# Relative attention: how the sync engine paces the query-part loads from the packed DRAM scratch into q6

A Trainium2 kernel in raw Bass, reviewed for correctness before it was run.

## The reference

~~~python
import numpy as np
import jax
import jax.numpy as jnp
def _softmax(x, axis=-1):
    return jax.nn.softmax(x, axis=axis)
def _gelu(x):
    return jax.nn.gelu(x, approximate=True)
def _silu(x):
    return jax.nn.silu(x)
def _sigmoid(x):
    return jax.nn.sigmoid(x)
def _layernorm(x, axis=-1, eps=1e-05):
    m = jnp.mean(x, axis=axis, keepdims=True)
    v = jnp.var(x, axis=axis, keepdims=True)
    return (x - m) / jnp.sqrt(v + eps)
def _scatter_add(tgt, idx, src, axis=0):
    return tgt.at[idx].add(src)
def _segment_sum(src, seg, n):
    return jax.ops.segment_sum(src, seg, n)
kernel_name = 'mk_flamingo_gated_d2_seqx_r4_8c0df9'
def setup_inputs(seed: int=0):
    np.random.seed(seed)
    _w = jnp.asarray
    def _rec_inputs():
        import jax
        import jax.numpy as jnp
        _rk = jax.random.key(seed)
        x = -0.0002928 + 1 * jax.random.normal(jax.random.fold_in(_rk, 1), (16, 256, 256), jnp.float32)
        _lenS = 256 - jax.random.randint(jax.random.fold_in(_rk, 7), (16,), 0, max(1, 256 // 4) + 1, jnp.int32)
        _lenS2 = 256 - jax.random.randint(jax.random.fold_in(_rk, 8), (16,), 0, max(1, 256 // 4) + 1, jnp.int32)
        _ctx_1024P = jax.random.normal(jax.random.fold_in(_rk, 11), (16, 16, 256), jnp.float32)
        _ctx_1024c = jax.random.dirichlet(jax.random.fold_in(_rk, 511), 0.3 * jnp.ones((16,), jnp.float32), (16, 256))
        _ctx_1024t = jnp.einsum('bsk,bkd->bsd', _ctx_1024c, _ctx_1024P)
        _ctx_1024t = _ctx_1024t * jax.lax.rsqrt(jnp.mean(jnp.square(_ctx_1024t)) + 1e-12) * 0.953939
        ctx_1024 = -1.39393e-06 + 0.999914 * (_ctx_1024t + 0.3 * jax.random.normal(jax.random.fold_in(_rk, 611), (16, 256, 256), jnp.float32))
        _g = jax.random.normal(jax.random.fold_in(_rk, 9001), (2, 2), jnp.float32)
        _g = jnp.sign(_g) * jnp.maximum(jnp.abs(_g), 1.0) + (_g == 0) * 1.0
        g_xattn = _g[0]
        g_ffn = _g[1]
        return (x, ctx_1024, g_xattn, g_ffn)
    x, ctx_1024, g_xattn, g_ffn = _rec_inputs()
    def _L0_xattn_setup():
        import jax, jax.numpy as jnp
        import numpy as np
        D_MODEL = 256
        NUM_HEADS = 16
        B, S = (2, 512)
        key = jax.random.key(seed)
        ks = jax.random.split(key, 11)
        scale = 1.0 / np.sqrt(D_MODEL)
        inp = {'q': jax.random.normal(ks[0], (B, S, D_MODEL), jnp.float32), 'k': jax.random.normal(ks[1], (B, S, D_MODEL), jnp.float32), 'v': jax.random.normal(ks[2], (B, S, D_MODEL), jnp.float32), 'w_q': jax.random.normal(ks[3], (D_MODEL, D_MODEL), jnp.float32) * scale, 'b_q': jax.random.normal(ks[4], (D_MODEL,), jnp.float32) * 0.01, 'w_k': jax.random.normal(ks[5], (D_MODEL, D_MODEL), jnp.float32) * scale, 'b_k': jax.random.normal(ks[6], (D_MODEL,), jnp.float32) * 0.01, 'w_v': jax.random.normal(ks[7], (D_MODEL, D_MODEL), jnp.float32) * scale, 'b_v': jax.random.normal(ks[8], (D_MODEL,), jnp.float32) * 0.01, 'w_o': jax.random.normal(ks[9], (D_MODEL, D_MODEL), jnp.float32) * scale, 'b_o': jax.random.normal(ks[10], (D_MODEL,), jnp.float32) * 0.01}
        return inp
    _L0_xattn_all = _L0_xattn_setup()
    _L0_xattn_in = {k: v for k, v in _L0_xattn_all.items() if k in ('w_q', 'b_q', 'w_k', 'b_k', 'w_v', 'b_v', 'w_o', 'b_o')}
    del _L0_xattn_all
    def _L0_ffn_setup():
        import jax, jax.numpy as jnp
        import numpy as np
        EPS = 1e-05
        def _quantize(W):
            gamma = jnp.mean(jnp.abs(W))
            return jnp.clip(jnp.round(W / (gamma + EPS)), -1.0, 1.0)
        key = jax.random.key(seed)
        k_x, k_w1, k_b1, k_w2, k_b2 = jax.random.split(key, 5)
        n_embd = 256
        d_ff = 4 * n_embd
        B, S = (4, 1024)
        bound1 = 1.0 / np.sqrt(n_embd)
        bound2 = 1.0 / np.sqrt(d_ff)
        x = jax.random.normal(k_x, (B, S, n_embd), dtype=jnp.float32)
        W1 = jax.random.uniform(k_w1, (d_ff, n_embd), jnp.float32, -bound1, bound1)
        b1 = jax.random.uniform(k_b1, (d_ff,), jnp.float32, -bound1, bound1)
        W2 = jax.random.uniform(k_w2, (n_embd, d_ff), jnp.float32, -bound2, bound2)
        b2 = jax.random.uniform(k_b2, (n_embd,), jnp.float32, -bound2, bound2)
        return {'x': x, 'W1': W1, 'b1': b1, 'W2': W2, 'b2': b2}
    _L0_ffn_all = _L0_ffn_setup()
    _L0_ffn_in = {k: v for k, v in _L0_ffn_all.items() if k in ('W1', 'b1', 'W2', 'b2')}
    del _L0_ffn_all
    def _L1_xattn_setup():
        import jax, jax.numpy as jnp
        import numpy as np
        N_HEADS = 16
        def _rel_emb(table, len_q, len_k):
            P = (table.shape[0] - 1) // 2
            rel = jnp.arange(len_k)[None, :] - jnp.arange(len_q)[:, None]
            idx = jnp.clip(rel, -P, P) + P
            return table[idx]
        key = jax.random.key(seed)
        ks = jax.random.split(key, 13)
        B, S, E = (2, 512, 256)
        P = 128
        d = E // N_HEADS
        s = 0.02
        return {'q': jax.random.normal(ks[0], (B, S, E), jnp.float32), 'k': jax.random.normal(ks[1], (B, S, E), jnp.float32), 'v': jax.random.normal(ks[2], (B, S, E), jnp.float32), 'Wq': jax.random.normal(ks[3], (E, E), jnp.float32) * s, 'bq': jnp.zeros((E,), jnp.float32), 'Wk': jax.random.normal(ks[4], (E, E), jnp.float32) * s, 'bk': jnp.zeros((E,), jnp.float32), 'Wv': jax.random.normal(ks[5], (E, E), jnp.float32) * s, 'bv': jnp.zeros((E,), jnp.float32), 'Wo': jax.random.normal(ks[6], (E, E), jnp.float32) * s, 'bo': jnp.zeros((E,), jnp.float32), 'rk_table': jax.random.normal(ks[7], (2 * P + 1, d), jnp.float32) * s, 'rv_table': jax.random.normal(ks[8], (2 * P + 1, d), jnp.float32) * s}
    _L1_xattn_all = _L1_xattn_setup()
    _L1_xattn_in = {k: v for k, v in _L1_xattn_all.items() if k in ('Wq', 'bq', 'Wk', 'bk', 'Wv', 'bv', 'Wo', 'bo', 'rk_table', 'rv_table')}
    del _L1_xattn_all
    def _L1_ffn_setup():
        import jax, jax.numpy as jnp
        import numpy as np
        B, S, H = (4, 256, 256)
        I = 128
        E = 64
        K = 8
        C = 256
        NS = 1
        key = jax.random.key(seed)
        ks = jax.random.split(key, 8)
        def w(k, shape, fan_in):
            return jax.random.normal(k, shape, jnp.float32) / np.float32(np.sqrt(fan_in))
        return {'hidden_states': jax.random.normal(ks[0], (B, S, H), jnp.float32), 'gate_w': w(ks[1], (E, H), H), 'shared_wg': w(ks[2], (I * NS, H), H), 'shared_wu': w(ks[3], (I * NS, H), H), 'shared_wd': w(ks[4], (H, I * NS), I * NS), 'expert_wg': w(ks[5], (E, I, H), H), 'expert_wu': w(ks[6], (E, I, H), H), 'expert_wd': w(ks[7], (E, H, I), I)}
    _L1_ffn_all = _L1_ffn_setup()
    _L1_ffn_in = {k: v for k, v in _L1_ffn_all.items() if k in ('gate_w', 'shared_wg', 'shared_wu', 'shared_wd', 'expert_wg', 'expert_wu', 'expert_wd')}
    del _L1_ffn_all
    return {'x': x, 'ctx_1024': ctx_1024, 'g_xattn': g_xattn, 'g_ffn': g_ffn, 'L0_xattn_w_q': _L0_xattn_in['w_q'], 'L0_xattn_b_q': _L0_xattn_in['b_q'], 'L0_xattn_w_k': _L0_xattn_in['w_k'], 'L0_xattn_b_k': _L0_xattn_in['b_k'], 'L0_xattn_w_v': _L0_xattn_in['w_v'], 'L0_xattn_b_v': _L0_xattn_in['b_v'], 'L0_xattn_w_o': _L0_xattn_in['w_o'], 'L0_xattn_b_o': _L0_xattn_in['b_o'], 'L0_ffn_W1': _L0_ffn_in['W1'], 'L0_ffn_b1': _L0_ffn_in['b1'], 'L0_ffn_W2': _L0_ffn_in['W2'], 'L0_ffn_b2': _L0_ffn_in['b2'], 'L1_xattn_Wq': _L1_xattn_in['Wq'], 'L1_xattn_bq': _L1_xattn_in['bq'], 'L1_xattn_Wk': _L1_xattn_in['Wk'], 'L1_xattn_bk': _L1_xattn_in['bk'], 'L1_xattn_Wv': _L1_xattn_in['Wv'], 'L1_xattn_bv': _L1_xattn_in['bv'], 'L1_xattn_Wo': _L1_xattn_in['Wo'], 'L1_xattn_bo': _L1_xattn_in['bo'], 'L1_xattn_rk_table': _L1_xattn_in['rk_table'], 'L1_xattn_rv_table': _L1_xattn_in['rv_table'], 'L1_ffn_gate_w': _L1_ffn_in['gate_w'], 'L1_ffn_shared_wg': _L1_ffn_in['shared_wg'], 'L1_ffn_shared_wu': _L1_ffn_in['shared_wu'], 'L1_ffn_shared_wd': _L1_ffn_in['shared_wd'], 'L1_ffn_expert_wg': _L1_ffn_in['expert_wg'], 'L1_ffn_expert_wu': _L1_ffn_in['expert_wu'], 'L1_ffn_expert_wd': _L1_ffn_in['expert_wd']}
def reference(x, ctx_1024, g_xattn, g_ffn, L0_xattn_w_q, L0_xattn_b_q, L0_xattn_w_k, L0_xattn_b_k, L0_xattn_w_v, L0_xattn_b_v, L0_xattn_w_o, L0_xattn_b_o, L0_ffn_W1, L0_ffn_b1, L0_ffn_W2, L0_ffn_b2, L1_xattn_Wq, L1_xattn_bq, L1_xattn_Wk, L1_xattn_bk, L1_xattn_Wv, L1_xattn_bv, L1_xattn_Wo, L1_xattn_bo, L1_xattn_rk_table, L1_xattn_rv_table, L1_ffn_gate_w, L1_ffn_shared_wg, L1_ffn_shared_wu, L1_ffn_shared_wd, L1_ffn_expert_wg, L1_ffn_expert_wu, L1_ffn_expert_wd):
    import jax
    import jax.numpy as jnp
    def _L0_xattn_ref(q, k, v, w_q, b_q, w_k, b_k, w_v, b_v, w_o, b_o):
        import jax, jax.numpy as jnp
        import numpy as np
        D_MODEL = 256
        NUM_HEADS = 16
        B, S = (2, 512)
        Bq, Sq, D = q.shape
        H = NUM_HEADS
        dh = D // H
        query = q @ w_q + b_q
        key = k @ w_k + b_k
        value = v @ w_v + b_v
        query = query.reshape(Bq, Sq, H, dh).transpose(0, 2, 1, 3)
        key = key.reshape(Bq, -1, H, dh).transpose(0, 2, 1, 3)
        value = value.reshape(Bq, -1, H, dh).transpose(0, 2, 1, 3)
        scores = jnp.einsum('bhqd,bhkd->bhqk', query, key)
        causal_mask = jnp.triu(jnp.ones((Sq, Sq), dtype=bool), k=1)
        scores = jnp.where(causal_mask[None, None], -jnp.inf, scores)
        attn = jax.nn.softmax(scores, axis=-1)
        data = jnp.einsum('bhqk,bhkd->bhqd', attn, value)
        data = data.transpose(1, 0, 2, 3).reshape(Bq, Sq, -1)
        return data @ w_o + b_o
    def _L0_ffn_ref(x, W1, b1, W2, b2):
        import jax, jax.numpy as jnp
        import numpy as np
        EPS = 1e-05
        def _quantize(W):
            gamma = jnp.mean(jnp.abs(W))
            return jnp.clip(jnp.round(W / (gamma + EPS)), -1.0, 1.0)
        Wq1 = _quantize(W1)
        Wq2 = _quantize(W2)
        h = jax.nn.relu(jnp.einsum('bsd,fd->bsf', x, Wq1) + b1)
        out = jnp.einsum('bsf,df->bsd', h, Wq2) + b2
        return out
    def _L1_xattn_ref(q, k, v, Wq, bq, Wk, bk, Wv, bv, Wo, bo, rk_table, rv_table):
        import jax, jax.numpy as jnp
        import numpy as np
        N_HEADS = 16
        def _rel_emb(table, len_q, len_k):
            P = (table.shape[0] - 1) // 2
            rel = jnp.arange(len_k)[None, :] - jnp.arange(len_q)[:, None]
            idx = jnp.clip(rel, -P, P) + P
            return table[idx]
        B, Sq, E = q.shape
        Sk = k.shape[1]
        H = N_HEADS
        d = E // H
        scale = jnp.sqrt(jnp.asarray(d, q.dtype))
        qh = (q @ Wq.T + bq).reshape(B, Sq, H, d).transpose(0, 2, 1, 3)
        kh = (k @ Wk.T + bk).reshape(B, Sk, H, d).transpose(0, 2, 1, 3)
        vh = (v @ Wv.T + bv).reshape(B, Sk, H, d).transpose(0, 2, 1, 3)
        qk = jnp.einsum('bhqd,bhkd->bhqk', qh, kh)
        r_k = _rel_emb(rk_table, Sq, Sk)
        q_rk = jnp.einsum('bhqd,qkd->bhqk', qh, r_k)
        attn = jax.nn.softmax((qk + q_rk) / scale, axis=-1)
        w1 = jnp.einsum('bhqk,bhkd->bhqd', attn, vh)
        r_v = _rel_emb(rv_table, Sq, Sk)
        w2 = jnp.einsum('bhqk,qkd->bhqd', attn, r_v)
        out = (w1 + w2).transpose(0, 2, 1, 3).reshape(B, Sq, E)
        return out @ Wo.T + bo
    def _L1_ffn_ref(hidden_states, gate_w, shared_wg, shared_wu, shared_wd, expert_wg, expert_wu, expert_wd):
        import jax, jax.numpy as jnp
        import numpy as np
        B, S, H = (4, 256, 256)
        I = 128
        E = 64
        K = 8
        C = 256
        NS = 1
        b, s, h = hidden_states.shape
        x = hidden_states.reshape(-1, h)
        T = x.shape[0]
        shared = jax.nn.silu(x @ shared_wg.T) * (x @ shared_wu.T) @ shared_wd.T
        scores = jax.nn.sigmoid(x @ gate_w.T)
        topw, topi = jax.lax.top_k(scores, K)
        topw = topw / topw.sum(-1, keepdims=True)
        e_flat = topi.reshape(-1)
        N = e_flat.shape[0]
        order = jnp.argsort(e_flat)
        sorted_e = e_flat[order]
        seg_start = jnp.searchsorted(sorted_e, jnp.arange(E))
        pos_sorted = (jnp.arange(N) - seg_start[sorted_e]).astype(jnp.int32)
        pos = jnp.zeros(N, jnp.int32).at[order].set(pos_sorted)
        tok = jnp.repeat(jnp.arange(T), K)
        xin = x[tok]
        buf = jnp.zeros((E, C, h), x.dtype).at[e_flat, pos].set(xin, mode='drop')
        g = jax.nn.silu(jnp.einsum('ech,eih->eci', buf, expert_wg))
        u = jnp.einsum('ech,eih->eci', buf, expert_wu)
        out_buf = jnp.einsum('eci,ehi->ech', g * u, expert_wd)
        rows = out_buf[e_flat, pos]
        routed = (rows.reshape(T, K, h) * topw[..., None]).sum(1)
        return (shared + routed).reshape(b, s, h)
    x = x + jnp.tanh(g_xattn[0]) * _L0_xattn_ref(_layernorm(x, axis=-1), ctx_1024, ctx_1024, L0_xattn_w_q, L0_xattn_b_q, L0_xattn_w_k, L0_xattn_b_k, L0_xattn_w_v, L0_xattn_b_v, L0_xattn_w_o, L0_xattn_b_o)
    x = x + jnp.tanh(g_ffn[0]) * _L0_ffn_ref(_layernorm(x, axis=-1), L0_ffn_W1, L0_ffn_b1, L0_ffn_W2, L0_ffn_b2)
    x = x + jnp.tanh(g_xattn[1]) * _L1_xattn_ref(_layernorm(x, axis=-1), ctx_1024, ctx_1024, L1_xattn_Wq, L1_xattn_bq, L1_xattn_Wk, L1_xattn_bk, L1_xattn_Wv, L1_xattn_bv, L1_xattn_Wo, L1_xattn_bo, L1_xattn_rk_table, L1_xattn_rv_table)
    x = x + jnp.tanh(g_ffn[1]) * _L1_ffn_ref(_layernorm(x, axis=-1), L1_ffn_gate_w, L1_ffn_shared_wg, L1_ffn_shared_wu, L1_ffn_shared_wd, L1_ffn_expert_wg, L1_ffn_expert_wu, L1_ffn_expert_wd)
    return x
_drawn_inputs = setup_inputs
def setup_inputs(seed=0):
    import zlib
    import numpy as np
    out = dict(_drawn_inputs(seed))
    spreads = {'g_ffn': (-1.0, 0.6),
     'L1_xattn_bq': (0.0, 0.8),
     'L1_xattn_bk': (0.0, 0.8),
     'L1_xattn_bv': (0.0, 0.8),
     'L1_xattn_bo': (0.0, 0.8)}
    factors = {'L0_xattn_b_q': 8.0,
     'L0_xattn_b_k': 8.0,
     'L0_xattn_b_v': 8.0,
     'L0_xattn_b_o': 8.0,
     'L0_ffn_b1': 8.0,
     'L0_ffn_b2': 8.0,
     'L1_xattn_Wq': 8.0,
     'L1_xattn_Wk': 8.0,
     'L1_xattn_Wv': 8.0,
     'L1_xattn_Wo': 8.0,
     'L1_xattn_rk_table': 8.0,
     'L1_xattn_rv_table': 8.0,
     'L1_ffn_gate_w': 8.0,
     'L1_ffn_shared_wg': 8.0,
     'L1_ffn_shared_wu': 8.0,
     'L1_ffn_shared_wd': 8.0,
     'L1_ffn_expert_wg': 8.0,
     'L1_ffn_expert_wu': 8.0,
     'L1_ffn_expert_wd': 8.0}
    for name, (base, spread) in spreads.items():
        noise = np.random.default_rng([zlib.crc32(name.encode()), seed]).standard_normal(out[name].shape)
        drawn = base * np.exp(spread * noise) if base else spread * noise
        out[name] = jnp.asarray(drawn.astype(out[name].dtype))
    for name, factor in factors.items():
        out[name] = (out[name] * factor).astype(out[name].dtype)
    return out
~~~

## The kernel before

This version passed the check below.

Parts that the change does not touch are left out, as marked.

~~~python
from contextlib import ExitStack
import numpy as np
import concourse.bass as bass
from concourse import mybir
F32 = mybir.dt.float32
F32R = mybir.dt.float32r
BF16 = mybir.dt.bfloat16
U32 = mybir.dt.uint32
ALU = mybir.AluOpType
ACT = mybir.ActivationFunctionType
AX = mybir.AxisListType
P = 128
B, S, D = 16, 256, 256
H, DH = 16, 16
NT = S // P
ND = D // P
T = B * S
EPS = 1e-5
START = 5
NEG = -1e30
Q_PARTS, K_PARTS = (0, 0, 1, 0, 2, 1), (0, 1, 0, 2, 0, 1)
PR = len(Q_PARTS) * DH
# ... lines 23 to 37 left out
def causal_attention(nc, x, ctx, g_xattn, w_q, b_q, w_k, b_k, w_v, b_v, w_o, b_o, x1, parts, zmix):
    with ExitStack() as stack:
        sb = lambda name, shape, dt: stack.enter_context(nc.sbuf_tensor("a_" + name, shape, dt))
        pb = lambda name, shape, dt: stack.enter_context(nc.psum_tensor("a_" + name, shape, dt))
        sems = []
        def sem(name):
            sems.append(nc.alloc_semaphore("a_" + name))
# ... lines 45 to 61 left out
        KR = PR + 2
# ... lines 63 to 83 left out
        mid_ready, low_ready, v_ready = sem("mid_ready"), sem("low_ready"), sem("v_ready")
        packed_out, packed_q, packed_k = sem("packed_out"), sem("packed_q"), sem("packed_k")
        scored, maxed, max_turned = sem("scored"), sem("maxed"), sem("max_turned")
        shift_ready, shift_set = sem("shift_ready"), sem("shift_set")
# ... lines 88 to 92 left out
        CT, XT, QK, V, FILLS = 0, 2, 4, 8, 9
        EARLY = 6
        TURN_Z, PRODUCT_Y = 6, 9
        CH = 12
# ... lines 97 to 99 left out
        NB = P // 32
# ... lines 101 to 106 left out
        HE = H // ND
# ... lines 108 to 119 left out
        def _(sp):
# ... lines 121 to 133 left out
            def step(b, par, front=True, load_next=True, mid=True, tail=True):
# ... lines 135 to 148 left out
                if front:
                    sp.wait_ge(packed_out, START + 96 * (b + 1) + 48)
                    for n in range(len(Q_PARTS)):
                        sp.dma_start(q6[1 - par][n * DH:(n + 1) * DH].rearrange("d (e h) t -> d e (h t)", e=ND),
                                     rows_of(parts[b + 1, Q_PARTS[n]])).then_inc(packed_q, 16)
                    pack_parts(b + 1, 1)
                    sp.wait_ge(packed_out, START + 96 * (b + 1) + 96)
# ... lines 156 to 331 left out
        def _(pe):
# ... lines 333 to 380 left out
            def step(b, par, front=True, load_next=True, mid=True, tail=True):
                for c in range(CH):
                    if mid:
                        t, n = (0, 4) if c < 4 else (1, 2)
                        h0, keys = (c * 4, P) if c < 4 else ((c - 4) * 2, S)
                        if c == 0:
                            pe.wait_ge(packed_q, START + 96 * b + 96)
                            pe.wait_ge(packed_k, START + 96 * b + 96)
                            pe.wait_ge(expd, START + b * CH)
# ... lines 390 to 456 left out
def ternary_ffn(nc, x1, g_ffn, w1, b1, w2, b2, x2, slots_in):
    F = w1.shape[1]
    NF = F // P
    G = 4
    R = T // (G * P)
    N = G * P
    with ExitStack() as stack:
        sb = lambda name, shape, dt: stack.enter_context(nc.sbuf_tensor("f_" + name, shape, dt))
        pb = lambda name, shape, dt: stack.enter_context(nc.psum_tensor("f_" + name, shape, dt))
        sems = []
        def sem(name):
            sems.append(stack.enter_context(nc.semaphore("f_" + name)))
# ... lines 469 to 484 left out
        NH = 4
# ... lines 486 to 600 left out
                for t in range(G):
                    if t == 2 and turn_next:
                        low_parts(r + 1)
                    dve.wait_ge(down_ready, START + r * G + t + 1)
                    dve.scalar_tensor_tensor(x_out[par][:, t, :], ps_out[t % 2][:, 0:D], tanh_g[:, 0:1], x_out[par][:, t, :],
                                             ALU.mult, ALU.add).then_inc(out_ready, 1)
            run(dve, step)
        @block.scalar
        def _(act):
            act.wait_ge(const_loaded, START + 16 * 5)
            act.activation(tanh_g[:], gate[:], ACT.Tanh).then_inc(tanh_ready, 1)
            def high_parts(r):
                for n in range(ND):
                    act.wait_ge(turned, START + r * ND + n + 1)
                    act.activation(xT_hi[:, n, :], ps_turn[n][:], ACT.Copy).then_inc(hi_copied, 1)
            high_parts(0)
            def step(pair, par, turn_next=True):
                r = 2 * pair + par
                for f in range(NF):
                    act.wait_ge(up_ready, START + r * NF + f + 1)
                    if f == 0:
                        act.wait_ge(down_ready, START + r * G)
                    act.activation(h_hi[:, f, :], ps_h[f % NH][:], ACT.Relu, bias=b1_col[:, f:f + 1]).then_inc(h_hi_ready, 1)
                if turn_next:
                    high_parts(r + 1)
            run(act, step)
        @block.tensor
        def _(pe):
            pe.wait_ge(summed, START + 2)
            pe.wait_ge(const_made, START + 4)
            pe.matmul(ps_out[0][:, 0:2], ones[:], sums[:], start=True, stop=True).then_inc(spread, 1)
            pe.wait_ge(weights_ready, START + 3)
            def turn(r):
                pe.wait_ge(xn_ready, START + r * G + G)
                pe.wait_ge(lo_copied, START + r * ND)
                for n in range(ND):
                    for t in range(G):
                        ins = pe.transpose(ps_turn[n][:, t * P:(t + 1) * P], xn[:, t, n * P:(n + 1) * P], ident[:])
                    ins.then_inc(turned, 1)
            turn(0)
            def step(pair, par, turn_next=True):
                r = 2 * pair + par
                pe.wait_ge(lo_copied, START + r * ND + ND)
                for f in range(NF):
                    if f >= NH:
                        pe.wait_ge(relu_ready, START + r * NF + f - NH + 1)
                    for e in range(ND):
                        for part in (xT_hi, xT_lo):
                            ins = pe.matmul(ps_h[f % NH][:], w1_q[:, e, f * P:(f + 1) * P], part[:, e, :],
                                            start=(e == 0 and part is xT_hi), stop=(e == ND - 1 and part is xT_lo))
                    ins.then_inc(up_ready, 1)
                pe.wait_ge(h_lo_ready, START + r * NF + NF)
                for t in range(G):
                    if t == 2 and turn_next:
                        turn(r + 1)
                    pe.wait_ge(out_ready, START + r * G + t - 1)
                    for f in range(NF):
                        for part in (h_hi, h_lo):
                            ins = pe.matmul(ps_out[t % 2][:, 0:D], part[:, f, t * P:(t + 1) * P], w2_q[:, f, :],
                                            start=(f == 0 and part is h_hi), stop=(f == NF - 1 and part is h_lo))
                    ins.then_inc(down_ready, 1)
            run(pe, step)
def relative_attention(nc, x2, ctx, g_xattn, w_q, b_q, w_k, b_k, w_v, b_v, w_o, b_o, rk_t, rv_table, x3, pack, rv_ext):
    NS = 2
    R = B // NS
    BH = NS * H
    NJ = 2 * S
    CLIP = (rk_t.shape[1] - 1) // 2
    LEFT = S - 1 - CLIP
    TAB = rk_t.shape[1]
    NW = 3 * P + 1
    Q_PARTS, K_PARTS = (0, 0, 0, 1, 1, 2), (0, 1, 2, 0, 1, 0)
    KEY_READS = ((0, 3), (3, 2), (5, 1))
    NR = len(KEY_READS)
    with ExitStack() as stack:
        sb = lambda name, shape, dt: stack.enter_context(nc.sbuf_tensor("r_" + name, shape, dt))
        pb = lambda name, shape, dt: stack.enter_context(nc.psum_tensor("r_" + name, shape, dt))
        sems = []
        def sem(name):
            sems.append(nc.alloc_semaphore("r_" + name))
            return sems[-1]
        ident, pick_row = sb("ident", [P, P], F32), sb("pick_row", [2 * BH, BH], BF16)
        neg_half = sb("neg_half", [P, NT], F32)
        wq, wk, wv, wo = (sb(n, [P, ND, D], F32) for n in ("wq", "wk", "wv", "wo"))
        wq_dh, wk_dh = sb("wq_dh", [P, ND, D], F32), sb("wk_dh", [P, ND, D], F32)
        bq, bk = sb("bq", [P, ND], F32), sb("bk", [P, ND], F32)
        bv, bo = sb("bv", [P, D], F32), sb("bo", [P, D], F32)
        gate, tanh_g = sb("gate", [P, 2], F32), sb("tanh_g", [P, 2], F32)
        rk6 = sb("rk6", [PR, NJ], BF16)
        rv = sb("rv", [P, NW * DH], F32)
        x_in, ctx_in = sb("x_in", [P, NT, D], F32), sb("ctx_in", [P, NT, D], F32)
        stats, moments, rstd = sb("stats", [P, NT, 6], F32), sb("moments", [P, NT, 2], F32), sb("rstd", [P, NT], F32)
        xT, cT = sb("xT", [P, ND, S], F32), sb("cT", [P, ND, S], F32)
        q_parts = [sb(f"q_{n}", [P, ND, S], BF16) for n in ("hi", "mid", "low")]
        k_parts = [sb(f"k_{n}", [P, ND, S], BF16) for n in ("hi", "mid", "low")]
        rest = [sb(f"rest{n}", [P, S], F32) for n in range(2)]
        q6, k6 = sb("q6", [PR, BH, S], BF16), sb("k6", [PR, BH, S], BF16)
        VC = DH + 1
        v_new, v_all = sb("v_new", [P, NT, BH, DH], F32), sb("v_all", [P, NT * BH * VC + 32 - VC], F32)
        v1 = v_all[:, 0:NT * BH * VC].rearrange("p (t h c) -> p t h c", t=NT, c=VC)
        score = [sb(f"score{t}", [P, NT, BH, P], F32) for t in range(NT)]
        row_max, shift = sb("row_max", [P, BH], F32), sb("shift", [2 * BH, P], BF16)
        w2_raw, w2 = sb("w2_raw", [P, BH, 32], F32), sb("w2", [P, BH // 4, P], F32)
        avT = sb("avT", [P, BH // 4, P], F32)
        rden, att = sb("rden", [P, BH], F32), sb("att", [P, BH, DH], F32)
        attT = att[:].rearrange("p h d -> p (h d)")
        x_out = sb("x_out", [P, NS, D], F32)
        key_max = [a[:].rearrange("p e t -> p (e t)") for a in (cT, xT)]
        rk_raw, rk_rest, rk_mid, rk_low = (score[1][0:PR, 0, 4 * n:4 * n + 4, :].rearrange("p h q -> p (h q)") for n in range(4))
        rk_mid, rk_low = (a.bitcast(BF16)[:, 0:NJ] for a in (rk_mid, rk_low))
        ps_proj = [pb(f"ps_proj{i}", [P, 512], F32) for i in range(2)]
        ps_s = [pb(f"ps_s{i}", [P, 512], F32) for i in range(2)]
        ps_t = [pb(f"ps_t{i}", [P, 512], F32) for i in range(2)]
        ps_b = [pb(f"ps_b{i}", [P, 512], F32) for i in range(2)]
        const_loaded, const_made, tanh_ready, folded = sem("const_loaded"), sem("const_made"), sem("tanh_ready"), sem("folded")
        bias_loaded = sem("bias_loaded")
        pool_step, dve_step, tick = sem("pool_step"), sem("dve_step"), sem("tick")
        table_out, table_set, rv_loaded = sem("table_out"), sem("table_set"), sem("rv_loaded")
        ctx_loaded, x_loaded, stats_done, moments_done = (sem(n) for n in ("ctx_loaded", "x_loaded", "stats_done", "moments_done"))
        var_ready, rstd_ready, xn_ready = sem("var_ready"), sem("rstd_ready"), sem("xn_ready")
        projected, inputs_copied, hi_ready, rest_ready = (sem(n) for n in ("projected", "inputs_copied", "hi_ready", "rest_ready"))
        mid_ready, low_ready = sem("mid_ready"), sem("low_ready")
        v_ready, v_placed, packed_out, packed_q, packed_k = (sem(n) for n in ("v_ready", "v_placed", "packed_out", "packed_q", "packed_k"))
        placed, place_copied, scored, added = sem("placed"), sem("place_copied"), sem("scored"), sem("added")
        key_maxed, turned, maxed, max_turned, shift_ready = (sem(n) for n in ("key_maxed", "turned", "maxed", "max_turned", "shift_ready"))
        spread, shifted, expd = sem("spread"), sem("shifted"), sem("expd")
        w2_done, w2_copied, w2_moved, av_done = (sem(n) for n in ("w2_done", "w2_copied", "w2_moved", "av_done"))
        av_copied, av_added, att_turned, inverted, att_ready = (sem(n) for n in ("av_copied", "av_added", "att_turned", "inverted", "att_ready"))
        z_turned, z_copied, res_loaded, base_ready = (sem(n) for n in ("z_turned", "z_copied", "res_loaded", "base_ready"))
        y_done, out_ready, out_written = sem("y_done"), sem("out_ready"), sem("out_written")
        CH = 16
        MC = 8
        CT, XT, QK, V, PER_BATCH = 0, 2, 4, 8, 9
        FILLS = NS * PER_BATCH
        def fill_at(c):
            if c < CH:
                return c - 2 if c >= 2 else None
            return CH - 2 + (c - CH) // 2 if c % 2 == 0 and c < CH + 8 else None
        NORM_1 = 9
        TAIL_SLOTS, TAIL_BANKS = ((8, 11, 14), (2, 6, 10)), (ps_b, ps_proj)
        block = stack.enter_context(nc.Block())
        x_rows = x2.rearrange("(i s) (t p) d -> i s p t d", s=NS, p=P)
        c_rows = ctx.rearrange("(i s) (t p) d -> i s p t d", s=NS, p=P)
        res_rows = x2.rearrange("(i s) (t p) d -> i t p s d", s=NS, p=P)
        o_rows = x3.rearrange("(i s) (t p) d -> i t p s d", s=NS, p=P)
        HE = H // ND
        by_dim = lambda a: a.rearrange("p t (e h d) -> p t e h d", e=ND, d=DH)
        by_head = lambda a: a.rearrange("p t (e d h) -> p t e h d", e=ND, d=DH)
        rows_of = lambda part: part.rearrange("s (e d h) t -> d s e (h t)", e=ND, d=DH)
        heads_of = lambda a: a.rearrange("d (s e h) t -> d s e (h t)", s=NS, e=ND)
        pack_i = pack.rearrange("(i s) n e t -> i (s n e t)", s=NS).rearrange("i (n s e t) -> i n s e t", n=6, s=NS, e=D)
        keys_i = pack.rearrange("(i s) n e t -> i (s n e t)", s=NS).rearrange("i (n d s e h t) -> i n d s e h t", n=6, d=DH, s=NS,
                                                                              e=ND, h=HE)
        key_rows = keys_i.rearrange("i n d s e h t -> i (n d) (s e h t)")
        def run(eng, step):
            step(-1, 1, back=False, tail=False)
            step(0, 0, tail=False, project_next=True)
            step(0, 1)
            with eng.Fori(1, R - 1) as i:
                step(i, 0, project_next=True)
                step(i, 1)
            step(R - 1, 0)
            step(R - 1, 1, front=False)
            step(R, 0, front=False, back=False)
        @block.sync
        def _(sp):
            for s in sems:
                sp.sem_inc(s, START)
            for dst, src in ((wq, w_q), (wk, w_k), (wv, w_v), (wo, w_o)):
                sp.dma_start(dst[:], src.rearrange("(t p) n -> p t n", p=P)).then_inc(const_loaded, 16)
            for dst, src in ((bv, b_v), (bo, b_o), (gate, g_xattn)):
                sp.dma_start(dst[:], src.partition_broadcast(P)).then_inc(const_loaded, 16)
            for n in range(PR // DH):
                sp.dma_start(rk_raw[n * DH:(n + 1) * DH, LEFT:LEFT + TAB], rk_t).then_inc(const_loaded, 16)
            sp.dma_start(rv_ext[0:LEFT], rv_table[0].partition_broadcast(LEFT)).then_inc(table_out, 16)
            sp.dma_start(rv_ext[LEFT:LEFT + TAB], rv_table).then_inc(table_out, 16)
            sp.dma_start(rv_ext[LEFT + TAB:], rv_table[TAB - 1].partition_broadcast(rv_ext.shape[0] - LEFT - TAB))\
                .then_inc(table_out, 16)
            def load(i, s):
                sp.wait_ge(projected, START + i * FILLS + (PER_BATCH * (s - 1) + QK))
                sp.dma_start(ctx_in[:], c_rows[i, s]).then_inc(ctx_loaded, 16)
                sp.dma_start(x_in[:], x_rows[i, s]).then_inc(x_loaded, 16)
            def pack_parts(i, s, k):
                for n, done in enumerate((hi_ready, mid_ready, low_ready)):
                    sp.wait_ge(done, START + i * 8 + s * 4 + 2 * k + 2)
                    if k == 0:
                        sp.dma_start(pack_i[i, n, s].rearrange("(e p) t -> p e t", p=P), q_parts[n][:]).then_inc(packed_out, 16)
                    else:
                        for e in range(ND):
                            sp.dma_start(keys_i[i, 3 + n, :, s, e], k_parts[n][:, e, :]).then_inc(packed_out, 16)
            def take_queries(i, first=False):
                sp.wait_ge(packed_out, START + i * 288 + 288)
                if not first:
                    sp.wait_ge(scored, START + i * (2 * CH))
                for n, part in enumerate(Q_PARTS):
                    sp.wait_ge(packed_q, START + 96 * i + 16 * n)
                    sp.dma_start(heads_of(q6[n * DH:(n + 1) * DH]), rows_of(pack_i[i, part])).then_inc(packed_q, 16)
            def take_keys(i, which):
                for r in which:
                    n, many = KEY_READS[r]
                    sp.wait_ge(packed_k, START + 16 * NR * i + 16 * r)
                    first = (3 + K_PARTS[n]) * DH
                    sp.dma_start(k6[n * DH:(n + many) * DH].rearrange("p h t -> p (h t)"),
                                 key_rows[i, first:first + many * DH]).then_inc(packed_k, 16)
            FIRST_KEYS, LAST_KEYS = range(0, 2), range(2, NR)
            sp.dma_start(ctx_in[:], c_rows[0, 0]).then_inc(ctx_loaded, 16)
            sp.dma_start(x_in[:], x_rows[0, 0]).then_inc(x_loaded, 16)
            sp.wait_ge(table_out, START + 48)
            sp.dma_start(rv[:], bass.AP(rv_ext.tensor, 0, [[DH, P], [1, NW * DH]])).then_inc(rv_loaded, 16)
            sp.wait_ge(folded, START + 10)
            for n, part in enumerate(K_PARTS):
                if part:
                    sp.dma_start(rk6[n * DH:(n + 1) * DH, :], (rk_mid, rk_low)[part - 1][n * DH:(n + 1) * DH, :])\
                        .then_inc(table_set, 16)
            load(0, 1)
            for s in range(NS):
                for k in range(2):
                    pack_parts(0, s, k)
            take_queries(0, first=True)
            take_keys(0, FIRST_KEYS)
            take_keys(0, LAST_KEYS)
            def step(i, t, front=True, back=True, tail=True, project_next=False):
                h = 2 * i + t
                if tail:
                    sp.wait_ge(out_written, START + 16 * (h - 1))
                    sp.dma_start(x_out[:], res_rows[i - 1 + t, 1 - t]).then_inc(res_loaded, 16)
                if project_next:
                    load(i + 1, 1)
                    for k in range(2):
                        pack_parts(i + 1, 0, k)
                if tail:
                    sp.wait_ge(out_ready, START + (h - 1) + 1)
                    sp.dma_start(o_rows[i - 1 + t, 1 - t], x_out[:]).then_inc(out_written, 16)
                if project_next:
                    for k in range(2):
                        pack_parts(i + 1, 1, k)
                    take_queries(i + 1)
                    take_keys(i + 1, FIRST_KEYS)
                if back:
                    sp.wait_ge(w2_copied, START + 2 * h + 2)
                    for j in range(4):
                        for q in range(4):
                            sp.dma_start(w2[32 * j:32 * j + DH, :, 32 * q:32 * q + 32],
                                         w2_raw[32 * q:32 * q + DH, :, :].rearrange("p (g j) q -> p g j q", j=4)[:, :, j, :])\
                                .then_inc(w2_moved, 16)
                if project_next:
                    take_keys(i + 1, LAST_KEYS)
            run(sp, step)
            sp.wait_ge(out_written, START + 16 * NT * R)
        @block.gpsimd
        def _(pool):
            pool.memset(ident[:], 0.0).then_inc(pool_step, 1)
            pool.wait_ge(pool_step, START + 1)
            pool.affine_select(out=ident[:], in_=ident[:], compare_op=ALU.not_equal, fill=1.0, base=0,
                               pattern=[[-1, P]], channel_multiplier=1).then_inc(const_made, 1)
            pool.memset(neg_half[:], -0.5).then_inc(const_made, 1)
            pool.memset(w2[:], 0.0).then_inc(const_made, 1)
            pool.memset(v_all[:], 0.0).then_inc(pool_step, 1)
            pool.wait_ge(pool_step, START + 2)
            pool.memset(v1[:, :, :, DH:DH + 1], 1.0).then_inc(const_made, 1)
            pool.wait_ge(const_made, START + 4)
            def invert(i, s):
                pool.wait_ge(var_ready, START + NS * i + s + 1)
                pool.tensor_tensor(rstd[:], moments[:, :, 1], neg_half[:], ALU.pow).then_inc(rstd_ready, 1)
            def take_low(i, s):
                for n in range(4):
                    _, mid_part, low_part = (q_parts, k_parts)[n // 2]
                    pool.wait_ge(mid_ready, START + i * 8 + s * 4 + n + 1)
                    pool.tensor_tensor(low_part[:, n % 2, :], rest[n % 2][:], mid_part[:, n % 2, :], ALU.subtract)\
                        .then_inc(low_ready, 1)
            for s in range(NS):
                invert(0, s)
                take_low(0, s)
            def step(i, t, front=True, back=True, tail=True, project_next=False):
                h = 2 * i + t
                if project_next:
                    invert(i + 1, 0)
                if t == 0 and back:
                    pool.wait_ge(v_ready, START + NS * i + NS)
                    pool.wait_ge(av_done, START + 2 * h)
                    pool.sem_inc(tick, 1)
                    pool.tensor_copy(v1[:, :, :, 0:DH], v_new[:]).then_inc(v_placed, 1)
                if tail:
                    pool.wait_ge(av_copied, START + 2 * (h - 1) + 2)
                    pool.wait_ge(w2_moved, START + 256 * (h - 1) + 256)
                    pool.tensor_tensor(avT[:], avT[:], w2[:], ALU.add).then_inc(av_added, 1)
                    pool.wait_ge(res_loaded, START + 16 * (h - 1) + 16)
                    pool.tensor_tensor(x_out[:], x_out[:], bcast(bo[:], NS), ALU.add).then_inc(base_ready, 1)
                if project_next:
                    take_low(i + 1, 0)
                    invert(i + 1, 1)
                    take_low(i + 1, 1)
            run(pool, step)
        @block.vector
        def _(dve):
            dve.wait_ge(const_loaded, START + 16 * (7 + PR // DH))
            for dst, src in ((wq_dh, wq), (wk_dh, wk)):
                for t in range(ND):
                    dve.tensor_copy(by_head(dst[:])[:, t], by_dim(src[:])[:, t]).then_inc(folded, 1)
            dve.wait_ge(tanh_ready, START + 1)
            dve.tensor_scalar(wo[:], wo[:], tanh_g[:, 1:2], None, ALU.mult).then_inc(dve_step, 1)
            dve.tensor_scalar(bo[:], bo[:], tanh_g[:, 1:2], None, ALU.mult).then_inc(dve_step, 1)
            right = LEFT + TAB
            dve.tensor_copy(rk_raw[:, 0:LEFT], rk_raw[:, LEFT:LEFT + 1].to_broadcast([PR, LEFT])).then_inc(dve_step, 1)
            dve.tensor_copy(rk_raw[:, right:], rk_raw[:, right - 1:right].to_broadcast([PR, NJ - right])).then_inc(dve_step, 1)
            dve.wait_ge(dve_step, START + 4)
            dve.tensor_copy(rk6[:], rk_raw).then_inc(folded, 1)
            dve.wait_ge(folded, START + 5)
            dve.tensor_tensor(rk_rest, rk_raw, rk6[:], ALU.subtract).then_inc(folded, 1)
            dve.wait_ge(folded, START + 6)
            dve.tensor_copy(rk_mid, rk_rest).then_inc(folded, 1)
            dve.wait_ge(folded, START + 7)
            dve.tensor_tensor(rk_low, rk_rest, rk_mid, ALU.subtract).then_inc(folded, 1)
            dve.wait_ge(const_made, START + 4)
            for n in range(2):
                rows = slice(n * BH, (n + 1) * BH)
                dve.tensor_copy(pick_row[rows, :], ident[rows, rows]).then_inc(folded, 1)
            def normalise(i, s):
                dve.wait_ge(x_loaded, START + i * 32 + s * 16 + 16)
                for t in range(NT):
                    dve.bn_stats(stats[:, t, :], x_in[:, t, :]).then_inc(stats_done, 1)
                dve.wait_ge(stats_done, START + i * 4 + s * 2 + NT)
                dve.sem_inc(tick, 1)
                for t in range(NT):
                    dve.bn_aggr(moments[:, t, :], stats[:, t, :]).then_inc(moments_done, 1)
                dve.wait_ge(moments_done, START + i * 4 + s * 2 + NT)
                dve.tensor_scalar(moments[:, :, 1], moments[:, :, 1], EPS, None, ALU.add).then_inc(var_ready, 1)
                dve.wait_ge(rstd_ready, START + i * NS + s + 1)
                for t in range(NT):
                    dve.tensor_scalar(x_in[:, t, :], x_in[:, t, :], moments[:, t, 0:1], rstd[:, t:t + 1],
                                      ALU.subtract, ALU.mult).then_inc(xn_ready, 1)
            def project(i, f):
                s, k = divmod(f, PER_BATCH)
                if f in (0, NORM_1):
                    normalise(i, f // NORM_1)
                if QK <= k < V:
                    n = k - QK
                    hi, bias = ((q_parts[0], bq), (k_parts[0], bk))[n // 2]
                    e, done = n % 2, START + i * 8 + s * 4 + n + 1
                    dve.wait_ge(hi_ready, done)
                    dve.wait_ge(low_ready, done - 2)
                    dve.scalar_tensor_tensor(rest[e][:], ps_proj[f % 2][:, 0:S], bias[:, e:e + 1],
                                             hi[:, e, :], ALU.add, ALU.subtract).then_inc(rest_ready, 1)
                if k == V:
                    dve.wait_ge(projected, START + i * FILLS + f + 1)
                    if s == 0:
                        dve.wait_ge(v_placed, START + i)
                    dve.tensor_tensor(v_new[:, :, s * H:(s + 1) * H, :],
                                      ps_proj[f % 2][:].rearrange("p (t h d) -> p t h d", t=NT, h=H),
                                      bcast(bv[:], NT).rearrange("p t (h d) -> p t h d", h=H), ALU.add).then_inc(v_ready, 1)
            for f in range(FILLS):
                project(0, f)
            def step(i, t, front=True, back=True, tail=True, project_next=False):
                h = 2 * i + t
                turn_0, _, product_y = TAIL_SLOTS[t]
                def take_tail(c):
                    if c in (turn_0, turn_0 + 1):
                        n = c - turn_0
                        dve.wait_ge(att_turned, START + 2 * (h - 1) + n + 1)
                        tile = TAIL_BANKS[t][n][:].rearrange("p (h c) -> p h c", c=32)
                        heads = slice(16 * n, 16 * n + 16)
                        dve.reciprocal(rden[:, heads], tile[:, :, DH]).then_inc(inverted, 1)
                        dve.wait_ge(inverted, START + 2 * (h - 1) + n + 1)
                        if n == 0:
                            dve.wait_ge(y_done, START + (h - 1))
                        dve.tensor_tensor(att[:, heads, :], tile[:, :, 0:DH],
                                          rden[:, heads].unsqueeze(2).to_broadcast([P, H, DH]), ALU.mult).then_inc(att_ready, 1)
                    if c == product_y:
                        dve.wait_ge(y_done, START + (h - 1) + 1)
                        dve.wait_ge(base_ready, START + (h - 1) + 1)
                        out = x_out[:].rearrange("p s d -> p (s d)")
                        dve.tensor_tensor(out, out, TAIL_BANKS[t][1][:], ALU.add).then_inc(out_ready, 1)
                def take_shift(m):
                    dve.wait_ge(spread, START + MC * h + m + 1)
                    part = score[t][:, :, 4 * m:4 * m + 4, :].rearrange("p k h q -> p k (h q)")
                    dve.tensor_tensor(part, part, bcast(ps_t[m % 2][:], NT), ALU.add).then_inc(shifted, 1)
                for c in range(CH):
                    if back and c and c % 2 == 0:
                        take_shift(c // 2 - 1)
                    if tail and t == 0:
                        take_tail(c)
                    if project_next and c >= 2:
                        project(i + 1, fill_at(c))
                if back:
                    take_shift(MC - 1)
                for c in range(CH):
                    if project_next and fill_at(CH + c) is not None:
                        project(i + 1, fill_at(CH + c))
                    if front:
                        k, h0 = c // 8, 4 * (c % 8)
                        if c % 8 == 0:
# ... lines 992 to 1097 left out
        def _(pe):
# ... lines 1099 to 1143 left out
            def step(i, t, front=True, back=True, tail=True, project_next=False):
# ... lines 1145 to 1171 left out
                for c in range(CH):
                    if front:
                        if c == 0 and t == 1:
                            pe.wait_ge(packed_q, START + 96 * (i + 1) + 96)
                        if c == 0:
                            pe.wait_ge(added, START + CH * (h + 1))
# ... lines 1178 to 1269 left out
def expert_ffn(nc, x3, g_ffn, gate_w, s_wg, s_wu, s_wd, e_wg, e_wu, e_wd, out, slots_in, slots_out, base, pick, weight):
    E, TOP, CAP = gate_w.shape[1], 8, 256
    I = s_wg.shape[1]
    G = 4
    R = T // (G * P)
    N = G * P
    C = CAP // P
    K16 = 16
    W = D + E
    ROUND = 1.5 * 2.0 ** 23
    BIG = 2.0 ** 20
    rows_w = nc.dram_tensor("rows_w_scratch", (T, W), F32, kind="Internal").ap()
    slot_map = nc.dram_tensor("slot_map_scratch", (E * C, P), F32, kind="Internal").ap()
    sums = [base.rearrange("b s d -> (b s) d"), slots_in[0:T]]
    keep = ExitStack()
    ident = keep.enter_context(nc.sbuf_tensor("k_ident", [P, P], F32))
    late_T = keep.enter_context(nc.sbuf_tensor("k_late_T", [E, T], F32))
    token = keep.enter_context(nc.sbuf_tensor("k_token", [P, E * C], U32))
    with ExitStack() as stack:
        sb = lambda name, shape, dt: stack.enter_context(nc.sbuf_tensor("m_" + name, shape, dt))
        pb = lambda name, shape, dt: stack.enter_context(nc.psum_tensor("m_" + name, shape, dt))
        sems = []
        def sem(name):
            sems.append(stack.enter_context(nc.semaphore("m_" + name)))
# ... lines 1294 to 1590 left out
    with ExitStack() as stack:
        sb = lambda name, shape, dt: stack.enter_context(nc.sbuf_tensor("e_" + name, shape, dt))
        pb = lambda name, shape, dt: stack.enter_context(nc.psum_tensor("e_" + name, shape, dt))
        sems = []
        def sem(name):
            sems.append(stack.enter_context(nc.semaphore("e_" + name)))
            return sems[-1]
        UN = 4
        ROWS = 7
        AHEAD = ROWS - 1
# ... lines 1601 to 1611 left out
        gathered = [stack.enter_context(nc.semaphore(f"e_gathered{i}")) for i in range(ROWS)]
        scattered = [stack.enter_context(nc.semaphore(f"e_scattered{i}")) for i in range(2)]
# ... lines 1614 to 1776 left out
TURNED = ("L0_ffn_W1", "L0_ffn_W2", "L1_xattn_Wq", "L1_xattn_Wk", "L1_xattn_Wv", "L1_xattn_Wo", "L1_xattn_rk_table",
          "L1_ffn_gate_w", "L1_ffn_shared_wg", "L1_ffn_shared_wu", "L1_ffn_shared_wd",
          "L1_ffn_expert_wg", "L1_ffn_expert_wu", "L1_ffn_expert_wd")
def kernel(**inputs):
# ... lines 1781 to 1784 left out
    for name, value in inputs.items():
# ... lines 1786 to 1790 left out
        a[name] = nc.dram_tensor(f"in_{name}", value.shape, mybir.dt.from_np(value.dtype), kind="ExternalInput").ap()
    out = nc.dram_tensor("out_x", (B, S, D), F32, kind="ExternalOutput").ap()
    parts = nc.dram_tensor("parts_scratch", (B, 6, D, S), BF16, kind="Internal").ap()
    x1 = nc.dram_tensor("x1_scratch", (B, S, D), F32, kind="Internal").ap()
    x2 = nc.dram_tensor("x2_scratch", (B, S, D), F32, kind="Internal").ap()
    x3 = nc.dram_tensor("x3_scratch", (B, S, D), F32, kind="Internal").ap()
    base = nc.dram_tensor("base_scratch", (B, S, D), F32, kind="Internal").ap()
    slots_in = nc.dram_tensor("slots_in_scratch", (64 * 256, D), F32, kind="Internal").ap()
    slots_out = nc.dram_tensor("slots_out_scratch", (64 * 256, D), F32, kind="Internal").ap()
    pick = nc.dram_tensor("pick_scratch", (T, 8), U32, kind="Internal").ap()
    weight = nc.dram_tensor("weight_scratch", (T, 8), F32, kind="Internal").ap()
    rv_ext = nc.dram_tensor("rv_scratch", (2 * S + 4, DH), F32, kind="Internal").ap()
    zmix = nc.dram_tensor("zmix_scratch", (B, H, S, DH), F32, kind="Internal").ap()
# ... lines 1804 to 1812 left out
~~~

## The change

The six DMAs that fill `q6` for a pair of batches used to run strictly one after another, each held until the previous one had completed. The change lets two of them be in flight, so the fixed completion latency of one load hides behind the next. The load two places back must still be counted on `packed_q` before another is issued. The total per trip stays at 96, so the tensor engine's wait before scoring is unchanged.

~~~diff
--- before.py
+++ after.py
@@ -792,9 +792,10 @@
                 sp.wait_ge(packed_out, START + i * 288 + 288)
                 if not first:
                     sp.wait_ge(scored, START + i * (2 * CH))
                 for n, part in enumerate(Q_PARTS):
-                    sp.wait_ge(packed_q, START + 96 * i + 16 * n)
+                    if n >= 2:
+                        sp.wait_ge(packed_q, START + 96 * i + 16 * (n - 1))
                     sp.dma_start(heads_of(q6[n * DH:(n + 1) * DH]), rows_of(pack_i[i, part])).then_inc(packed_q, 16)
             def take_keys(i, which):
                 for r in which:
                     n, many = KEY_READS[r]
~~~

## The check

The check is the build for the chip, then a run in the instruction-level simulator with its race detector on. The run must end, and the outputs must be finite and agree with the reference within bounds. The ways it can end:

A. it passes
B. a data race: two accesses to the same memory (SBUF, PSUM or DRAM) that nothing orders, a PSUM bank conflict among them
C. a semaphore race: a wait that different increments can meet, or an increment or clear that is not ordered with a wait and can change what the wait sees
D. deadlock or hang: instructions wait on each other for ever, whether the build finds the cycle, the simulator stops, or the run times out
E. NaN or inf turns up in an output or on the way
F. wrong values: finite, but they differ from the reference by more than the check allows
G. a read of memory that was never written or still holds another tile's data, or an access out of bounds
H. the build refuses the kernel: no space, an operand or instruction that the hardware rules do not allow, or a check of the builder such as low-precision accumulation
I. the chip stops the program with an error

## The review, before the run

The edit touches one wait on one semaphore, `packed_q`. The buffer is `q6`, the source is `pack`, the issuer is the sync engine, and the consumer is the tensor engine.

**q6 destinations.** DMA n writes partitions `n * DH:(n + 1) * DH`. The six slices are disjoint, so two or more in flight do not overlap. Safe.

**DRAM source.** Every load follows `sp.wait_ge(packed_out, START + i * 288 + 288)`. Per trip `pack_parts` adds 2 × (3 × 16 + 3 × 2 × 16) = 288, so that wait needs every pack write. Several loads reading one part (`Q_PARTS` is 0,0,0,1,1,2) only read. Safe.

**q6 reuse across trips.** The old n = 0 wait for `START + 96 * i` is gone. Its ordering survives through `sp.wait_ge(scored, START + i * (2 * CH))`. Batch-pair i−1 was scored only after the tensor engine had waited for that pair's full 96 on `packed_q`. So the previous six loads have finished, and nothing of them is pending when DMA 0 is issued. Trip 0 has no predecessor. Safe.

**Consumer.** The tensor engine waits for `START + 96 * (i + 1) + 96`. That needs all six loads of the trip, and the next trip's loads are held behind `scored`. The total has only one way to be reached. Safe. `packed_k` and `take_keys` are unchanged and still serial.

**Deadlock.** At n = 2..5 the waits are 16, 32, 48 and 64 above 96·i. By then 32, 48, 64 and 80 have been issued, so every wait can be met. No hang.

**The intermediate waits.** Trace trip 0:
- DMA 0 and DMA 1 are issued with no wait between them. Both carry `.then_inc(packed_q, 16)`.
- n = 2 waits for `START + 16`, with 32 increments outstanding. DMA 0's 16, DMA 1's 16, or a mixture of both can satisfy it.
- n = 3 waits for `START + 32` with three loads issued. Any two of them, or pieces of all three, can satisfy it.
- n = 4 and n = 5 repeat the pattern.

Sharing the sync queue gives no order of completion. The Trainium skill's "DMA: Bandwidth & Descriptors" says that completion is not FIFO per issuing engine. It also says that two DMAs in flight on one semaphore can satisfy a lower threshold before the earlier one has landed, and it advises one semaphore per in-flight slot. So "the load two back is done" is not what `16 * (n - 1)` proves.

No data depends on these waits; they only throttle. The final value and the numbers in `q6` would therefore come out right. A detector that judges semaphores, however, looks at whether a wait has a unique set of increments behind it, and here it does not.

The surrounding code keeps that discipline. In the old version each intermediate `packed_q` wait equalled everything issued so far. `take_keys` does the same. The causal attention issues all six query loads with no intermediate wait on `packed_q` in the code shown. The expert stage allocates a list, `e_gathered{i}`, with one semaphore per row buffer. None of the visible DMA waits accepts part of what is in flight on its own semaphore, so the earlier pass is no evidence that such a wait is tolerated.

**Numerics, shapes, build rules.** Access patterns, dtypes and instruction kinds are unchanged. No uninitialised read appears, because scoring still needs all 96.

The place that deserves the least trust is `sp.wait_ge(packed_q, START + 96 * i + 16 * (n - 1))` at n = 2, first reached in `take_queries(0, first=True)`. The remaining doubt is whether the detector treats same-queue DMA increments as ordered, in which case the version passes.

Chances: A 15%, B 3%, C 79%, D 1%, E 0%, F 1%, G 0.5%, H 0.5%, I 0%.

Forecast: C.

## The result

The version failed with a semaphore race.

~~~text
SemaphoreRace: SP (I-4661) waits for semaphore $156 r_packed_q >= 21, which can be met by SP (I-4658) (incremented it to 21) and also by SP (I-4659) (incremented it to 37): on hardware the wait may pass after either.
~~~

## The repair

A later version passed the same check. Against the failing version:

~~~diff
--- before.py
+++ after.py
@@ -714,19 +714,20 @@
         ps_b = [pb(f"ps_b{i}", [P, 512], F32) for i in range(2)]
         const_loaded, const_made, tanh_ready, folded = sem("const_loaded"), sem("const_made"), sem("tanh_ready"), sem("folded")
         bias_loaded = sem("bias_loaded")
         pool_step, dve_step, tick = sem("pool_step"), sem("dve_step"), sem("tick")
         table_out, table_set, rv_loaded = sem("table_out"), sem("table_set"), sem("rv_loaded")
         ctx_loaded, x_loaded, stats_done, moments_done = (sem(n) for n in ("ctx_loaded", "x_loaded", "stats_done", "moments_done"))
         var_ready, rstd_ready, xn_ready = sem("var_ready"), sem("rstd_ready"), sem("xn_ready")
         projected, inputs_copied, hi_ready, rest_ready = (sem(n) for n in ("projected", "inputs_copied", "hi_ready", "rest_ready"))
         mid_ready, low_ready = sem("mid_ready"), sem("low_ready")
-        v_ready, v_placed, packed_out, packed_q, packed_k = (sem(n) for n in ("v_ready", "v_placed", "packed_out", "packed_q", "packed_k"))
+        v_ready, v_placed, packed_out, packed_k = (sem(n) for n in ("v_ready", "v_placed", "packed_out", "packed_k"))
+        packed_q = [sem(f"packed_q{n}") for n in range(2)]
         placed, place_copied, scored, added = sem("placed"), sem("place_copied"), sem("scored"), sem("added")
         key_maxed, turned, maxed, max_turned, shift_ready = (sem(n) for n in ("key_maxed", "turned", "maxed", "max_turned", "shift_ready"))
         spread, shifted, expd = sem("spread"), sem("shifted"), sem("expd")
         w2_done, w2_copied, w2_moved, av_done = (sem(n) for n in ("w2_done", "w2_copied", "w2_moved", "av_done"))
         av_copied, av_added, att_turned, inverted, att_ready = (sem(n) for n in ("av_copied", "av_added", "att_turned", "inverted", "att_ready"))
         z_turned, z_copied, res_loaded, base_ready = (sem(n) for n in ("z_turned", "z_copied", "res_loaded", "base_ready"))
         y_done, out_ready, out_written = sem("y_done"), sem("out_ready"), sem("out_written")
         CH = 16
         MC = 8
@@ -787,21 +788,20 @@
                         sp.dma_start(pack_i[i, n, s].rearrange("(e p) t -> p e t", p=P), q_parts[n][:]).then_inc(packed_out, 16)
                     else:
                         for e in range(ND):
                             sp.dma_start(keys_i[i, 3 + n, :, s, e], k_parts[n][:, e, :]).then_inc(packed_out, 16)
             def take_queries(i, first=False):
                 sp.wait_ge(packed_out, START + i * 288 + 288)
                 if not first:
                     sp.wait_ge(scored, START + i * (2 * CH))
                 for n, part in enumerate(Q_PARTS):
-                    if n >= 2:
-                        sp.wait_ge(packed_q, START + 96 * i + 16 * (n - 1))
-                    sp.dma_start(heads_of(q6[n * DH:(n + 1) * DH]), rows_of(pack_i[i, part])).then_inc(packed_q, 16)
+                    sp.wait_ge(packed_q[n % 2], START + 48 * i + 16 * (n // 2))
+                    sp.dma_start(heads_of(q6[n * DH:(n + 1) * DH]), rows_of(pack_i[i, part])).then_inc(packed_q[n % 2], 16)
             def take_keys(i, which):
                 for r in which:
                     n, many = KEY_READS[r]
                     sp.wait_ge(packed_k, START + 16 * NR * i + 16 * r)
                     first = (3 + K_PARTS[n]) * DH
                     sp.dma_start(k6[n * DH:(n + many) * DH].rearrange("p h t -> p (h t)"),
                                  key_rows[i, first:first + many * DH]).then_inc(packed_k, 16)
             FIRST_KEYS, LAST_KEYS = range(0, 2), range(2, NR)
             sp.dma_start(ctx_in[:], c_rows[0, 0]).then_inc(ctx_loaded, 16)
@@ -1167,19 +1167,20 @@
                         for s in range(NS):
                             for e in range(ND):
                                 n = s * ND + e
                                 ins = pe.matmul(TAIL_BANKS[t][1][:, s * D:(s + 1) * D], attT[:, n * P:(n + 1) * P], wo[:, e, :],
                                                 start=(e == 0), stop=(e == ND - 1))
                         ins.then_inc(y_done, 1)
                 for c in range(CH):
                     if front:
                         if c == 0 and t == 1:
-                            pe.wait_ge(packed_q, START + 96 * (i + 1) + 96)
+                            for n in range(2):
+                                pe.wait_ge(packed_q[n], START + 48 * (i + 1) + 48)
                         if c == 0:
                             pe.wait_ge(added, START + CH * (h + 1))
                         if c >= 2:
                             pe.wait_ge(place_copied, START + CH * (h + 1) + c - 1)
                         for n in range(16):
                             q = q_first + 16 * (c % 8) + n
                             j = (c // 8) * P - q + S - 1
                             ins = pe.matmul(ps_s[c % 2][:].rearrange("p (h q) -> p q h", h=BH)[:, n, :], rk6[:, j:j + P], q6[:, :, q],
                                             start=True, stop=True)
~~~

## Why

The fault is in the failing version's `take_queries`:

`if n >= 2:`
`    sp.wait_ge(packed_q, START + 96 * i + 16 * (n - 1))`

All six loads carry `.then_inc(packed_q, 16)`, so two loads in flight feed one semaphore.

With `START = 5`, the wait at i = 0, n = 2 is for 5 + 0 + 16 = 21. That is the value in the message, and it belongs to the prologue call `take_queries(0, first=True)`. By then loads 0 and 1 have been issued with no wait between them. In issue order load 0 takes the semaphore from 5 to 21 and load 1 takes it from 21 to 37. Those are the two incrementers the message names, I-4658 to 21 and I-4659 to 37.

For the detector, nothing orders their increments. If some of load 1's increments land early, they help to bring the semaphore to 21, and the wait passes while load 0 is still open. The value 21 therefore does not say which load is done. The old wait, `START + 96 * i + 16 * n`, was always equal to everything issued so far, so only one set of increments could meet it.

The same shape repeats at n = 3, 4 and 5. The waits there are 37, 53 and 69, while the loads already issued can bring the semaphore to 53, 69 and 85. The message reports only the first such wait; that the later ones would be reported too is not run.

The repair splits the semaphore: `packed_q = [sem(f"packed_q{n}") for n in range(2)]`. Load n waits on and increments `packed_q[n % 2]`, with the threshold `START + 48 * i + 16 * (n // 2)`. For semaphore 0 the waits are at `START + 48 * i` plus 0, 16 and 32, before loads 0, 2 and 4. For semaphore 1 they are the same, before loads 1, 3 and 5. Each wait again equals everything issued so far on its own semaphore, so at most one load is open per semaphore. When the wait passes, load n − 2 has landed.

This is a cure and not a way round the check. Two loads can still overlap, and the wait now proves what it was meant to prove. It agrees with the rule in the Trainium skill's "DMA: Bandwidth & Descriptors": one semaphore per in-flight slot.

The other changed lines follow from the split. The tensor engine must now wait for both semaphores, each at `START + 48 * (i + 1) + 48`, because three loads of 16 go to each per trip. Taking `packed_q` out of the tuple is bookkeeping. The list is built through `sem`, so both semaphores are in `sems` and get their initial `START` from the sync engine's loop.

The repair also brings back a wait before loads 0 and 1. In the code shown those look redundant: `scored` already places the previous trip's scoring, and the full `packed_q` count before it, ahead of them. Whether the repair would pass without them is not run. How much time the overlap saves is not shown either.

## On a chip

The wait can pass early on a chip, since the Trainium skill's "DMA: Bandwidth & Descriptors" states that completion is not FIFO per issuing engine and that two DMAs sharing a semaphore can meet a lower threshold before the earlier one has landed. By the code shown it would do no harm to data: the six loads write disjoint slices of `q6`, the tensor engine waits for all 96, and the early pass only lets more than two loads be in flight. No chip run is shown.

## The review in hindsight

The review was right, in the letter and in the place. The deciding step was to set the threshold beside the increments outstanding: "n = 2 waits for `START + 16`, with 32 increments outstanding." It then refused to take the sync queue as an order of completion. The place it trusted least, n = 2 in `take_queries(0, first=True)`, is the wait for 21 in the message.

It also kept two questions apart. It found that no data depends on the intermediate waits, and still forecast a failure because a wait with no unique set of increments behind it is a fault in itself.

Its 15% for a pass rested on the detector perhaps treating same-queue DMA increments as ordered; the run shows that it does not.

## What to carry to other kernels

When a change lets a second DMA be in flight, compare each wait's threshold with the sum of all increments that may have been issued on that semaphore by the time the wait is tested. If the threshold is lower, the DMAs it counts may still be open, and another was issued with no wait for them, different DMAs can meet it, and a shared issuing queue does not put their completions in order. Give each in-flight slot its own semaphore, check that every wait equals everything issued on it, and split the consumer's final wait to match. Harmless data does not excuse the wait: here the destinations were disjoint and the final count complete, and the check still failed.
